# A change to a kernel

A Trainium2 kernel in Tile for eight cores. Each change is traced through the code before it is run; then its result is given, and at the end why.

## The inputs

From the reference program:

~~~python
kernel_name = 'mk_hybrid_d1_jaxref_r8_95f911'
~~~

The reference program's inputs, by name, type and shape, before any split over the cores:

~~~text
L0_attn_a_x: bfloat16 [2, 1024, 128]
L0_attn_a_W_kv_down: bfloat16 [128, 128]
L0_attn_a_W_k_up: bfloat16 [128, 128]
L0_attn_a_W_v_up: bfloat16 [128, 128]
L0_attn_a_W_q: bfloat16 [128, 128]
L0_attn_a_W_q_rope: bfloat16 [128, 32]
L0_attn_a_W_k_rope: bfloat16 [128, 32]
L0_attn_a_W_o: bfloat16 [128, 128]
L0_attn_b_qkv_weights: bfloat16 [128, 384]
L0_ffn_router_w: bfloat16 [8, 128]
L0_ffn_w1: bfloat16 [8, 128, 512]
L0_ffn_b1: bfloat16 [8, 512]
L0_ffn_w2: bfloat16 [8, 512, 128]
L0_ffn_b2: bfloat16 [8, 128]
~~~

## The kernel

This version passes the check below.

~~~python
import numpy as np
import ml_dtypes
from concourse import mybir
import concourse.bass as bass
BF = mybir.dt.bfloat16
F32 = mybir.dt.float32
AF = mybir.ActivationFunctionType
ALU = mybir.AluOpType
AX = mybir.AxisListType
EPS = 1e-5
CAP = 257
GROUPS = [list(range(8))]
def input_shard_spec():
    return {"L0_attn_a_x": ("core_a", None, None)}
def _bf(a):
    return np.ascontiguousarray(np.asarray(a, dtype=np.float32).astype(ml_dtypes.bfloat16))
def _constants():
    p = np.arange(128)
    ident = np.eye(128)
    s2 = np.zeros((128, 128))
    for a in range(2):
        for b in range(2):
            for r in range(32):
                s2[64 + 32 * a + r, 64 + 32 * b + r] = 1
    m127 = np.eye(128)
    m127[127, :] = -1
    m127[:, 127] = 0
    blk = (p[:, None] // 64 == p[None, :] // 64) * 1.0
    hma = np.where(p[:, None] < 64, (p[:, None] // 8 == np.arange(8)[None, :]), 1.0)
    hmb = (p[:, None] % 16 == np.arange(16)[None, :]) * 1.0
    cst = np.concatenate([ident, s2, m127, blk, hma, hmb], axis=1)
    inv = 1.0 / 10000.0 ** (np.arange(0, 32, 2, dtype=np.float32) / 32)
    inv = inv.astype(np.float32)
    f = np.concatenate([inv, inv])
    def table(t, head):
        ang = (t.astype(np.float32)[None, :] * f[:, None]).astype(np.float32)
        return np.concatenate([np.full((64, len(t)), head), np.cos(ang), np.sin(ang)], axis=0)
    kt = table(np.arange(1024), 1.0)
    m = np.arange(256)
    per_core = []
    for c in range(4):
        t = 128 * (m // 32) + 32 * c + m % 32
        mask = (p[:, None] <= 32 * c + np.arange(32)[None, :]) * 1.0
        pick = (p[:, None] < 16) * (p[:, None] % 8 == 2 * c + p[None, :] // 64) * 1.0
        own = (p[:, None] == 32 * c + np.arange(32)[None, :]) * 1.0
        per_core.append(np.concatenate([table(t, 0.0), mask, pick, own], axis=1))
    j = p % 64
    q = 1.0 / 64
    cf = np.stack([j * q, j * q**2 - q, -q + 0 * j, j * q**3 - q**2, -q**2 + 0 * j,
                   (p < 64) * q**3, (p >= 64) * q**3, (p == 0) * 1.0, (p == 64) * 1.0,
                   np.full(128, EPS), np.full(128, -0.5)] + [np.full(128, -0.5)] * 5, axis=1)
    return _bf(cst), _bf(kt), _bf(np.stack(per_core)), np.ascontiguousarray(cf.astype(np.float32))
def kernel(tc, ins, outs):
    nc = tc.nc
    x = ins["L0_attn_a_x"]
    out = outs[0]
    cst_np, kt_np, pc_np, cf_np = _constants()
    cst_d = nc.inline_tensor(cst_np, name="cst")
    kt_d = nc.inline_tensor(kt_np, name="ktab")
    pc_d = nc.inline_tensor(pc_np, name="percore")
    cf_d = nc.inline_tensor(cf_np, name="cf")
    pid = nc.partition_id()
    c = pid % 4
    r0 = (pid // 4) * 4
    with tc.sbuf_pool(name="sb", bufs=1) as sb, \
            tc.sbuf_pool(name="wk", bufs=2) as wk, \
            tc.psum_pool(name="big", bufs=2) as big, \
            tc.psum_pool(name="hp", bufs=2) as hp, \
            tc.psum_pool(name="sm", bufs=2) as sm, \
            tc.manual_schedule():
        def t(shape, dt, name):
            return sb.tile(shape, dt, name=name)
        def w(shape, dt, name, bufs=2):
            return wk.tile(shape, dt, name=name, bufs=bufs)
        def ps(shape, dt=F32):
            return sm.tile(shape, dt, name="ps")
        def ph(shape, dt=F32):
            return hp.tile(shape, dt, name="ph")
        def psbig(shape):
            return big.tile(shape, F32, name="pb")
        V, A, P, PE = nc.vector, nc.scalar, nc.gpsimd, nc.tensor
        xb = t([128, 8, 128], BF, "xb")
        xv = x[0].rearrange("(a p) d -> p a d", p=128)
        cst = t([128, 536], BF, "cst_s")
        wd = t([128, 128], BF, "wd")
        fr = t([128, 320], BF, "fr")
        wq = t([128, 160], BF, "wq")
        kt = t([128, 1024], BF, "kt")
        pc = t([128, 448], BF, "pc")
        cf = t([128, 16], F32, "cf")
        nc.sync.dma_start(out=xb[:, 0:4, :], in_=xv[:, 0:4, :])
        A.dma_start(out=wd[:], in_=ins["L0_attn_a_W_kv_down"][:, :])
        A.dma_start(out=cst[:], in_=cst_d[:, :])
        P.dma_start(out=wq[:, 0:128], in_=ins["L0_attn_a_W_q"][:, :])
        P.dma_start(out=wq[:, 128:160], in_=ins["L0_attn_a_W_q_rope"][:, :])
        A.dma_start(out=fr[:, 0:128], in_=ins["L0_attn_a_W_k_up"][:, :])
        A.dma_start(out=fr[:, 128:160], in_=ins["L0_attn_a_W_k_rope"][:, :])
        A.dma_start(out=fr[:, 192:320], in_=ins["L0_attn_a_W_v_up"][:, :])
        nc.sync.dma_start(out=pc[:], in_=pc_d[bass.ds(c, 1), :, :].rearrange("o p f -> p (o f)"))
        nc.sync.dma_start(out=xb[:, 4:8, :], in_=xv[:, 4:8, :])
        nc.sync.dma_start(out=kt[:, 0:512], in_=kt_d[:, 0:512])
        nc.sync.dma_start(out=kt[:, 512:1024], in_=kt_d[:, 512:1024])
        nc.sync.dma_start(out=cf[:], in_=cf_d[:, :])
        wo = t([128, 128], BF, "wo")
        nc.sync.dma_start(out=wo[:], in_=ins["L0_attn_a_W_o"][:, :])
        rw = t([8, 128], BF, "rw")
        nc.sync.dma_start(out=rw[:], in_=ins["L0_ffn_router_w"][:, :])
        w1 = t([128, 8, 512], BF, "w1")
        w1b = t([127, 8, 512], BF, "w1b")
        w1d = ins["L0_ffn_w1"]
        nc.sync.dma_start(out=w1[0:127, :, :], in_=w1d[:, 0:127, :].rearrange("e d h -> d e h"))
        nc.sync.dma_start(out=w1[127:128, :, :], in_=ins["L0_ffn_b1"][:, :].unsqueeze(0))
        nc.sync.dma_start(out=w1b[:], in_=w1d[:, 127:128, :].rearrange("e o h -> o e h").broadcast_to([127, 8, 512]))
        wqkv = t([128, 384], BF, "wqkv")
        nc.sync.dma_start(out=wqkv[:], in_=ins["L0_attn_b_qkv_weights"][:, :])
        w2 = t([128, 8, 4, 128], BF, "w2")
        nc.sync.dma_start(out=w2[:], in_=ins["L0_ffn_w2"][:, :, :].rearrange("e (k p) d -> p e k d", k=4))
        b2 = t([1, 8, 128], BF, "b2")
        nc.sync.dma_start(out=b2[:], in_=ins["L0_ffn_b2"][:, :].unsqueeze(0))
        ident, s2, m127, blk = (cst[:, 128 * i:128 * i + 128] for i in range(4))
        hmas, hmbs = cst[:, 512:520], cst[:, 520:536]
        mask, pick, own = pc[:, 256:288], pc[0:16, 288:416], pc[:, 416:448]
        wqa = t([128, 2, 128], BF, "wqa")
        wqr = t([128, 128], BF, "wqr")
        P.memset(wqa[:], 0.0)
        P.memset(wqr[:], 0.0)
        va = t([128, 8, 16, 9], BF, "va")
        P.memset(va[:, :, :, 8:9], 1.0)
        hma = t([128, 8, 128], BF, "hma")
        hmb = t([128, 16, 128], BF, "hmb")
        ones = t([128, 128], BF, "ones")
        onesf = t([128, 128], F32, "onesf")
        pt = [t([128, 4, 16, 128], BF, "pt0"), t([128, 8, 16, 128], BF, "pt1")]
        zf = [t([128, 128], BF, f"zf{i}") for i in range(2)]
        nh = t([128, 4], F32, "nh")
        V.memset(nh[:], -0.5)
        epst = t([128, 1], F32, "epst")
        V.memset(epst[:], EPS)
        dum = t([128, 1], F32, "dum")
        def rstd(mv, n, name):
            ve = w([128, n], F32, "ve" + name)
            V.tensor_scalar_add(ve[:], mv[:, :, 1], EPS)
            r = w([128, n], F32, "rs" + name)
            P.tensor_tensor(r[:], ve[:], nh[:, 0:n], ALU.pow)
            return r
        def stats(srcs, name):
            n = len(srcs)
            st = w([128, n, 6], F32, "st" + name)
            mv = w([128, n, 2], F32, "mv" + name)
            for a, s in enumerate(srcs):
                V.bn_stats(st[:, a, :], s)
            for a in range(n):
                V.bn_aggr(mv[:, a, :], st[:, a, :])
            return mv
        tp = ps([128, 128], BF)
        PE.transpose(tp[:], wd[:], ident)
        wdT = t([128, 128], BF, "wdT")
        A.copy(wdT[:], tp[:])
        P.tensor_copy(wqr[:, 64:96], wq[:, 128:160])
        P.tensor_copy(wqr[:, 112:128], wq[:, 128:144])
        P.tensor_copy(wqa[:, :, 0:64], wq[:, 0:128].rearrange("p (g f) -> p g f", g=2))
        P.tensor_copy(hma[:], hmas.unsqueeze(2).broadcast_to([128, 8, 128]))
        V.tensor_scalar_mul(wqr[:, 96:112], wq[:, 144:160], -1.0)
        A.activation(out=dum[:], in_=epst[:], func=AF.Sqrt)
        mv0 = stats([xb[:, a, :] for a in range(4)], "x")
        sd = w([128, 4], F32, "sd")
        A.activation(out=sd[:], in_=mv0[:, :, 1], func=AF.Sqrt, bias=epst[:])
        r0_ = w([128, 4], F32, "r0_")
        V.reciprocal(r0_[:], sd[:])
        A.activation(out=dum[:], in_=sd[:, 0:1], func=AF.Exp)
        P.tensor_scalar_mul(fr[:, 160:176], fr[:, 144:160], -1.0)
        P.tensor_copy(fr[:, 176:192], fr[:, 128:144])
        fp = ps([128, 320])
        PE.matmul(fp[:], lhsT=wdT[:], rhs=fr[:], start=True, stop=True)
        wka = t([128, 2, 128], BF, "wka")
        wva = t([128, 128], BF, "wva")
        A.copy(wka[:, :, 0:64], fp[:, 0:128].rearrange("p (g f) -> p g f", g=2))
        A.copy(wka[:, :, 64:128], fp[:, 128:192].unsqueeze(1).broadcast_to([128, 2, 64]))
        A.copy(wva[:], fp[:, 192:320])
        ztA = t([128, 1024], BF, "ztA")
        ka = t([128, 2, 1024], BF, "ka")
        zo = t([128, 2, 128], BF, "zo")
        qa = [t([128, 2, 8, 128], BF, f"qa{i}") for i in range(2)]
        zz = [t([128, 4, 128], BF, f"zz{q}") for q in range(2)]
        def z_norm(q, mv, r, a, eng):
            eng.tensor_scalar(zz[q][:, a, :], xb[:, 4 * q + a, :], mv[:, a, 0:1], r[:, a:a + 1], ALU.subtract, ALU.mult)
        def own_z(hf, eng_copy):
            tz = ph([128, 128])
            for i in range(4):
                PE.matmul(tz[:, 32 * i:32 * i + 32], lhsT=zz[hf][:, i, :], rhs=own, start=(i == 0), stop=(i == 3), skip_group_check=True)
            eng_copy(zo[:, hf, :], tz[:])
        def q_proj(hf):
            qp = ps([128, 128])
            PE.matmul(qp[:], lhsT=wqr[:], rhs=zo[:, hf, :], start=True, stop=True)
            pr = w([128, 128], BF, "pr")
            V.tensor_mul(pr[:], qp[:], pc[:, 128 * hf:128 * hf + 128])
            return pr
        def q_sum(hf, pr, eng_copy):
            qp2 = ps([128, 2, 128])
            for g in range(2):
                PE.matmul(qp2[:, g, :], lhsT=wqa[:, g, :], rhs=zo[:, hf, :], start=(g == 0), stop=False, skip_group_check=True)
            for g in range(2):
                PE.matmul(qp2[:, g, :], lhsT=s2, rhs=pr[:], start=False, stop=True, skip_group_check=True)
            qb = w([128, 2, 128], BF, "qb")
            eng_copy(qb[:], qp2[:])
            return qb
        def q_expand(hf, qb, g):
            V.tensor_mul(qa[hf][:, g], qb[:, g].unsqueeze(1).broadcast_to([128, 8, 128]), hma[:])
        def z_trans(q, eng_copy):
            tz = ps([128, 4, 128], BF)
            for a in range(4):
                PE.transpose(tz[:, a, :], zz[q][:, a, :], ident)
            eng_copy(ztA[:, 512 * q:512 * q + 512], tz[:].rearrange("p a f -> p (a f)"))
        def k_proj(q, g):
            kp = ph([128, 512])
            PE.matmul(kp[:], lhsT=wka[:, g, :], rhs=ztA[:, 512 * q:512 * q + 512], start=True, stop=True)
            V.tensor_mul(ka[:, g, 512 * q:512 * q + 512], kp[:], kt[:, 512 * q:512 * q + 512])
        def v_proj(q, eng_copy):
            vp = ph([128, 4, 128])
            for a in range(4):
                J = 4 * q + a
                PE.matmul(vp[:, a, :], lhsT=ztA[:, 128 * J:128 * J + 128], rhs=wva[:], start=True, stop=True)
            eng_copy(va[:, 4 * q:4 * q + 4, :, 0:8], vp[:].rearrange("p a (h f) -> p a h f", h=16))
        def drain(*gens):
            live = list(gens)
            while live:
                live = [g for g in live if next(g, StopIteration) is not StopIteration]
        for a in range(4):
            z_norm(0, mv0, r0_, a, V)
        own_z(0, V.tensor_copy)
        z_trans(0, A.copy)
        pr = q_proj(0)
        k_proj(0, 0)
        qb = q_sum(0, pr, A.copy)
        k_proj(0, 1)
        q_expand(0, qb, 0)
        q_expand(0, qb, 1)
        mv1 = stats([xb[:, 4 + a, :] for a in range(4)], "x")
        v_proj(0, A.copy)
        def pool_fills():
            for J, n in ((1, 32), (2, 64), (3, 96)):
                P.memset(pt[0][:, J, :, 0:n], 0.0)
            P.memset(ones[:], 1.0)
            P.memset(onesf[:], 1.0)
            for J, n in ((1, 32), (2, 64), (3, 96)):
                P.memset(pt[1][:, J + 4, :, 0:n], 0.0)
            for i in range(2):
                P.memset(zf[i][:, 127:128], 1.0)
        pool_fills()
        wqb = t([128, 128], BF, "wqb")
        wkb = t([128, 8, 2, 32], BF, "wkb")
        def pool_late():
            P.tensor_copy(hmb[:], hmbs.unsqueeze(2).broadcast_to([128, 16, 128]))
            P.tensor_copy(wqb[:].rearrange("d (b h) -> d b h", b=8), wqkv[:, 0:128].rearrange("d (h b) -> d b h", b=8))
            P.memset(wkb[:], 0.0)
            for par in range(2):
                P.tensor_copy(wkb[:, :, par, 16 * par:16 * par + 16], wqkv[:, 128:256].rearrange("d (h j) -> d j h", j=8))
        class Attn:
            def __init__(self, k_lhsT, q_rhs, scale, pre=None):
                self.k, self.q, self.scale, self.pre = k_lhsT, q_rhs, scale, pre
                self.units = []
                for hf in range(2):
                    b = 4 * hf
                    tri = [("p", b, 0), ("p", b, 2), ("p", b + 1, 2), ("s", b + 1, b + 3), ("p", b + 2, 2)]
                    full = [("p", J, il) for J in range(b) for il in (0, 2)]
                    done = [[], [b], [], [b + 1], [b + 2, b + 3]] + [[J] if il else [] for _, J, il in full]
                    for u, d in zip(tri + full, done):
                        self.units.append((hf, u, d))
                self.acc = [None, None]
                self.n = [0, 0]
            def front(self, idx):
                hf, (kind, J, o), _ = self.units[idx]
                P_ = pt[hf]
                if kind == "p":
                    s = psbig([128, 16, 64])
                    for g in range(2):
                        PE.matmul(s[:, 8 * g:8 * g + 8, :], lhsT=self.k(g, J), rhs=self.q(hf, g, 32 * o, 64), start=True, stop=True)
                    A.activation(out=P_[:, J, :, 32 * o:32 * o + 64], in_=s[:], func=AF.Exp, scale=self.scale)
                else:
                    s = psbig([128, 2, 16, 32])
                    for u, JJ in enumerate((J, o)):
                        il = JJ - 4 * hf
                        for g in range(2):
                            PE.matmul(s[:, u, 8 * g:8 * g + 8, :], lhsT=self.k(g, JJ), rhs=self.q(hf, g, 32 * il, 32), start=True, stop=True)
                    for u, JJ in enumerate((J, o)):
                        il = JJ - 4 * hf
                        A.activation(out=P_[:, JJ, :, 32 * il:32 * il + 32], in_=s[:, u], func=AF.Exp, scale=self.scale)
            def domask(self, idx):
                hf, (kind, J, o), _ = self.units[idx]
                for JJ, il in ([(J, o)] if kind == "p" else [(J, J - 4 * hf), (o, o - 4 * hf)]):
                    if JJ == 4 * hf + il:
                        sl = pt[hf][:, JJ, :, 32 * il:32 * il + 32]
                        V.tensor_mul(sl, sl, mask.unsqueeze(1).broadcast_to([128, 16, 32]))
            def back(self, idx):
                hf, _, dn = self.units[idx]
                nJ = 4 if hf == 0 else 8
                for J in dn:
                    if self.acc[hf] is None:
                        self.acc[hf] = ph([128, 16, 9])
                    acc = self.acc[hf]
                    first = self.n[hf] == 0
                    self.n[hf] += 1
                    for h in range(16):
                        PE.matmul(acc[:, h, :], lhsT=pt[hf][:, J, h, :], rhs=va[:, J, h, :], start=(first and h == 0), stop=(self.n[hf] == nJ), skip_group_check=True)
                return self.n[hf] == nJ and dn
            def run(self, sides, post):
                N = len(self.units)
                for idx in range(N):
                    self.front(idx)
                    sides[:] = [g for g in sides if next(g, StopIteration) is not StopIteration]
                    if idx:
                        self.domask(idx - 1)
                        if self.back(idx - 1):
                            sides.append(post(0))
                drain(*sides)
        rT = t([128, 8], BF, "rT")
        xr = [t([128, 128], F32, f"xr{i}") for i in range(2)]
        def router_weights():
            tpr = ps([128, 8], BF)
            PE.transpose(tpr[:], rw[:], ident[0:8, 0:8])
            rT0 = t([128, 8], BF, "rT0")
            V.tensor_copy(rT0[:], tpr[:])
            yield
            rp2 = ps([128, 8])
            PE.matmul(rp2[:], lhsT=m127, rhs=rT0[:], start=True, stop=True)
            V.tensor_copy(rT[:], rp2[:])
            yield
        def w1_prep():
            for e in range(8):
                V.tensor_sub(w1[0:127, e], w1[0:127, e], w1b[:, e])
                yield
        class Moe:
            def __init__(self, tag):
                self.tag = tag
                self.zT = [None, None]
                self.sc = t([128, 2, 8], F32, "sc" + tag)
                self.SCT = [t([16, 8, 128], BF, f"SCT{tag}{i}") for i in range(2)]
                self.s0 = t([128, 512], F32, "s0" + tag)
                self.y = [None, None]
                self.bc = [None, None]
            def front(self, hf, src):
                mv = stats([src[:]], "m")
                r = rstd(mv, 1, "m")
                V.tensor_scalar(zf[hf][:, 0:127], src[:, 0:127], mv[:, 0, 0:1], r[:, 0:1], ALU.subtract, ALU.mult)
                yield
                tz = ps([128, 128], BF)
                PE.transpose(tz[:], zf[hf][:], ident)
                self.zT[hf] = w([128, 128], BF, "zT")
                V.tensor_copy(self.zT[hf][:], tz[:])
                yield
                lp = ps([128, 8])
                PE.matmul(lp[:], lhsT=self.zT[hf][:], rhs=rT[:], start=True, stop=True)
                nm = w([128, 1], F32, "nm")
                V.tensor_reduce(nm[:], lp[:], axis=AX.X, op=ALU.max)
                V.tensor_scalar_mul(nm[:], nm[:], -0.5)
                th = w([128, 8], F32, "th")
                A.activation(out=th[:], in_=lp[:], func=AF.Tanh, scale=0.5, bias=nm[:])
                yield
                V.tensor_scalar(th[:], th[:], -1.0, 1.0, ALU.mult, ALU.add)
                V.reciprocal(th[:], th[:])
                ex = w([128, 8], F32, "ex")
                V.tensor_scalar(ex[:], th[:], 2.0, -1.0, ALU.mult, ALU.add)
                sm_ = w([128, 1], F32, "sm_")
                V.tensor_reduce(sm_[:], ex[:], axis=AX.X, op=ALU.add)
                V.reciprocal(sm_[:], sm_[:])
                sf = w([128, 8], F32, "sf")
                V.tensor_scalar_mul(sf[:], ex[:], sm_[:, 0:1])
                hl = w([128, 16], BF, "hl")
                V.tensor_copy(hl[:, 0:8], sf[:])
                V.tensor_sub(hl[:, 8:16], sf[:], hl[:, 0:8])
                tl = ps([16, 128], BF)
                PE.transpose(tl[:], hl[:], ident)
                hT = w([16, 128], BF, "hT")
                V.tensor_copy(hT[:], tl[:])
                with tc.collective(replica_groups=GROUPS, shared_outs=[self.SCT[hf][:]], sems=1) as cc:
                    inc = cc.remote_dma_broadcast_einops(self.SCT[hf][:], hT[:], remote_sem=cc.sems[0], repeat="R p f -> S p R f")
                    cc.wait_inc(cc.sems[0], inc, acquire=[self.SCT[hf][:]])
                V.tensor_add(self.sc[:, hf, :], hl[:, 0:8], hl[:, 8:16])
                yield
            def spread(self, hf):
                bc = ps([128, 4, 128])
                PE.matmul(bc[:], lhsT=pick, rhs=self.SCT[hf][:, bass.ds(r0, 4), :], start=True, stop=True)
                if hf == 0:
                    V.tensor_copy(self.s0[:], bc[:].rearrange("p a f -> p (a f)"))
                self.bc[hf] = bc
                yield
            def search(self):
                q = 1.0 / 64
                junk = w([128, 512], BF, "junk")
                junka = w([128, 512], BF, "junka")
                cand = cf[:, 0:1]
                lo = None
                for rnd in range(3):
                    cd = w([128, 1], F32, "cd")
                    ca = w([128, 1], F32, "ca")
                    A.activation(out=junka[:], in_=self.bc[1][:].rearrange("p a f -> p (a f)"), func=AF.Sign, scale=-1.0, bias=cand, accum_out=ca[:])
                    V.tensor_scalar(junk[:], self.s0[:], cand, None, ALU.is_ge, ALU.add, accum_out=cd[:])
                    ind = w([128, 1], BF if rnd < 2 else F32, f"ind{rnd // 2}")
                    V.scalar_tensor_tensor(ind[:], cd[:], 2.0, ca[:], ALU.mult, ALU.is_gt)
                    nn = ps([128, 2])
                    if rnd < 2:
                        PE.matmul(nn[:, 0:1], lhsT=blk, rhs=ind[:], start=True, stop=True)
                        base, dec = (cf[:, 1:2], cf[:, 2:3]) if rnd == 0 else (None, None)
                        cn = w([128, 1], F32, "cn")
                        if rnd == 0:
                            V.tensor_scalar(cn[:], nn[:, 0:1], q, cf[:, 1:2], ALU.mult, ALU.add)
                            lo = w([128, 2], F32, "lo1")
                            V.tensor_scalar(lo[:, 0:1], nn[:, 0:1], q, cf[:, 2:3], ALU.mult, ALU.add)
                            V.tensor_add(lo[:, 1:2], lo[:, 0:1], cf[:, 3:4])
                        else:
                            V.tensor_scalar(cn[:], nn[:, 0:1], q * q, lo[:, 1:2], ALU.mult, ALU.add)
                            lo2 = w([128, 1], F32, "lo2")
                            V.tensor_scalar(lo2[:], nn[:, 0:1], q * q, -q * q - q ** 3, ALU.mult, ALU.add)
                            V.tensor_add(lo2[:], lo2[:], lo[:, 0:1])
                            lp2 = w([128, 2], F32, "lp2")
                            V.tensor_scalar_mul(lp2[:], cf[:, 7:9], lo2[:, 0:1])
                        cand = cn[:, 0:1]
                        yield
                    else:
                        m2 = w([128, 2], F32, "m2")
                        V.tensor_scalar_mul(m2[:], cf[:, 5:7], ind[:, 0:1])
                        PE.matmul(nn[:], lhsT=onesf[:], rhs=lp2[:], start=True, stop=False)
                        PE.matmul(nn[:], lhsT=onesf[:], rhs=m2[:], start=False, stop=True)
                        tr = w([128, 2], F32, "tr")
                        V.tensor_copy(tr[:], nn[:])
                        yield
                TH = w([128, 8, 2], F32, "TH")
                with tc.collective(replica_groups=GROUPS, shared_outs=[TH[:]], sems=1) as cc:
                    inc = cc.remote_dma_broadcast_einops(TH[:], tr[:], remote_sem=cc.sems[0], repeat="R p f -> S p R f")
                    cc.wait_inc(cc.sems[0], inc, acquire=[TH[:]])
                self.gate = w([128, 2, 8], F32, "gate")
                thv = TH[:, bass.ds(r0, 4), :].rearrange("p r e -> p (r e)")
                V.tensor_tensor(self.gate[:], self.sc[:], thv.unsqueeze(1).broadcast_to([128, 2, 8]), ALU.is_ge)
                V.tensor_mul(self.gate[:], self.gate[:], self.sc[:])
                yield
            def ffn(self, hf):
                y = self.y[hf] = psbig([128, 8, 128])
                for q in range(2):
                    PE.matmul(y[:, 4 * q:4 * q + 4, :], lhsT=ones[0:1, :], rhs=b2[:, 4 * q:4 * q + 4, :], start=True, stop=False, skip_group_check=True)
                gs = {}
                def second(e):
                    for k in range(4):
                        PE.matmul(y[:, e, :], lhsT=gs[e][:, k, :], rhs=w2[:, e, k, :], start=False, stop=(e % 4 == 3 and k == 3), skip_group_check=True)
                for e in range(8):
                    h = ph([128, 4, 128])
                    for k in range(4):
                        PE.matmul(h[:, k, :], lhsT=w1[:, e, 128 * k:128 * k + 128], rhs=self.zT[hf][:], start=True, stop=True)
                    gs[e] = w([128, 4, 128], BF, "g", bufs=3)
                    A.activation(out=gs[e][:], in_=h[:], func=AF.Gelu)
                    if e:
                        second(e - 1)
                    yield
                second(7)
                yield
            def combine(self, hf, last=None):
                for e in range(8):
                    dst = last if (last is not None and e == 7) else xr[hf][:]
                    V.scalar_tensor_tensor(dst, self.y[hf][:, e, :], self.gate[:, hf, e:e + 1], xr[hf][:], ALU.mult, ALU.add)
        def layer(att, sides, normalize, tag):
            moe = Moe(tag)
            def post(hf):
                acc = att.acc[hf]
                rec = w([128, 16], F32, "rec")
                V.reciprocal(rec[:], acc[:, :, 8])
                yield from normalize(hf, acc, rec, moe)
                if hf == 0:
                    yield from moe.spread(0)
            att.run(sides, post)
            f0 = moe.ffn(0)
            next(f0)
            att.back(len(att.units) - 1)
            p1 = post(1)
            for g in (p1, f0) * 4:
                next(g, None)
            while next(p1, StopIteration) is not StopIteration:
                next(f0, None)
            f1 = moe.ffn(1)
            sp = moe.spread(1)
            next(f0, None)
            next(sp)
            next(f0, None)
            next(f1, None)
            drain(f0)
            next(f1, None)
            drain(sp)
            se = moe.search()
            for _ in range(4):
                next(se)
                next(f1, None)
                next(f1, None)
            drain(f1, se)
            return moe
        SCA = 1.0 / float(np.sqrt(40.0))
        attA = Attn(lambda g, J: ka[:, g, 128 * J:128 * J + 128], lambda hf, g, lo_, n: qa[hf][:, g, :, lo_:lo_ + n], SCA)
        def normA(hf, acc, rec, moe):
            ob = w([128, 16, 8], BF, "ob")
            V.tensor_mul(ob[:], acc[:, :, 0:8], rec[:].unsqueeze(2).broadcast_to([128, 16, 8]))
            yield
            to = ps([128, 128], BF)
            PE.transpose(to[:], ob[:].rearrange("p h f -> p (h f)"), ident)
            oT = w([128, 128], BF, "oT")
            V.tensor_copy(oT[:], to[:])
            yield
            x1 = ps([128, 128])
            for i in range(4):
                PE.matmul(x1[32 * i:32 * i + 32, :], lhsT=own, rhs=xb[:, 4 * hf + i, :], start=True, stop=False, skip_group_check=True)
            PE.matmul(x1[:], lhsT=oT[:], rhs=wo[:], start=False, stop=True, skip_group_check=True)
            V.tensor_copy(xr[hf][:], x1[:])
            yield from moe.front(hf, xr[hf])
        def startup_rest():
            r1 = rstd(mv1, 4, "x")
            for a in range(4):
                z_norm(1, mv1, r1, a, V)
            yield
            z_trans(1, A.copy)
            own_z(1, V.tensor_copy)
            yield
            k_proj(1, 0)
            pr1 = q_proj(1)
            yield
            k_proj(1, 1)
            qb1 = q_sum(1, pr1, V.tensor_copy)
            yield
            q_expand(1, qb1, 0)
            q_expand(1, qb1, 1)
            v_proj(1, A.copy)
            yield
            yield from router_weights()
            pool_late()
            yield from w1_prep()
        moeA = layer(attA, [startup_rest()], normA, "a")
        zbt = t([128, 2, 128], BF, "zbt")
        qB = [t([128, 16, 128], BF, f"qB{i}") for i in range(2)]
        zB = t([128, 1024], BF, "zB")
        zBv = zB[:].rearrange("d (h i c r) -> d h c i r", h=2, i=4, c=4)
        def to_b(hf):
            moeA.combine(hf)
            mv = stats([xr[hf][:]], "m")
            r = rstd(mv, 1, "m")
            zb = w([128, 128], BF, "zb")
            V.tensor_scalar(zb[:], xr[hf][:], mv[:, 0, 0:1], r[:, 0:1], ALU.subtract, ALU.mult)
            tz = ps([128, 128], BF)
            PE.transpose(tz[:], zb[:], ident)
            V.tensor_copy(zbt[:, hf, :], tz[:])
            zall = t([128, 8, 128], BF, f"zall{hf}")
            with tc.collective(replica_groups=GROUPS, shared_outs=[zall[:]], sems=1) as cc:
                inc = cc.remote_dma_broadcast_einops(zall[:], zbt[:, hf, :], remote_sem=cc.sems[0], repeat="R p f -> S p R f")
                cc.wait_inc(cc.sems[0], inc, acquire=[zall[:]])
            return zall
        def q_b(hf):
            qp = ps([128, 128])
            PE.matmul(qp[:], lhsT=wqb[:], rhs=zbt[:, hf, :], start=True, stop=True)
            qb = w([128, 128], BF, "qbB")
            A.copy(qb[:], qp[:])
            V.tensor_mul(qB[hf][:], qb[:].unsqueeze(1).broadcast_to([128, 16, 128]), hmb[:])
        def z_b(hf, zall):
            V.tensor_copy(zBv[:, hf], zall[:, bass.ds(r0, 4), :].rearrange("d c (i r) -> d c i r", i=4))
        za0 = to_b(0)
        za1 = to_b(1)
        q_b(0)
        z_b(0, za0)
        z_b(1, za1)
        zBb = zB[:].rearrange("d (j b) -> d b j", b=8)
        kB = t([128, 8, 128], BF, "kB")
        def k_b(J, eng_copy):
            kp = ps([128, 128])
            for b in range(8):
                PE.matmul(kp[32 * (b // 2):32 * (b // 2) + 32, :], lhsT=wkb[:, J, b % 2, :], rhs=zBb[:, b, :], start=(b % 2 == 0), stop=(b % 2 == 1), skip_group_check=True)
            eng_copy(kB[:, J, :], kp[:])
        def v_b(q, eng_copy):
            vp = ps([128, 4, 128])
            for a in range(4):
                J = 4 * q + a
                PE.matmul(vp[:, a, :], lhsT=zB[:, 128 * J:128 * J + 128], rhs=wqkv[:, 256:384], start=True, stop=True)
            eng_copy(va[:, 4 * q:4 * q + 4, :, 0:8], vp[:].rearrange("p a (h f) -> p a h f", h=16))
        def rest_b():
            k_b(1, V.tensor_copy)
            yield
            v_b(0, V.tensor_copy)
            yield
            k_b(2, V.tensor_copy)
            k_b(3, V.tensor_copy)
            yield
            q_b1()
            k_b(4, V.tensor_copy)
            yield
            k_b(5, V.tensor_copy)
            k_b(6, V.tensor_copy)
            yield
            k_b(7, V.tensor_copy)
            v_b(1, V.tensor_copy)
            yield
        def q_b1():
            qp = ps([128, 128])
            PE.matmul(qp[:], lhsT=wqb[:], rhs=zbt[:, 1, :], start=True, stop=True)
            qb = w([128, 128], BF, "qbB")
            V.tensor_copy(qb[:], qp[:])
            V.tensor_mul(qB[1][:], qb[:].unsqueeze(1).broadcast_to([128, 16, 128]), hmb[:])
        k_b(0, A.copy)
        SCB = 1.0 / float(np.sqrt(8.0))
        attB = Attn(lambda g, J: kB[:, J, :], lambda hf, g, lo_, n: qB[hf][:, 8 * g:8 * g + 8, lo_:lo_ + n], SCB)
        def normB(hf, acc, rec, moe):
            of = w([128, 16, 8], F32, "of")
            V.tensor_mul(of[:], acc[:, :, 0:8], rec[:].unsqueeze(2).broadcast_to([128, 16, 8]))
            V.tensor_add(xr[hf][:], xr[hf][:], of[:].rearrange("p h f -> p (h f)"))
            yield from moe.front(hf, xr[hf])
        moeB = layer(attB, [rest_b()], normB, "b")
        fo = t([128, 2, 128], BF, "fo")
        for hf in range(2):
            moeB.combine(hf, fo[:, hf, :])
            fin = t([128, 8, 128], BF, f"fin{hf}")
            with tc.collective(replica_groups=GROUPS, shared_outs=[fin[:]], sems=1) as cc:
                inc = cc.remote_dma_broadcast_einops(fin[:], fo[:, hf, :], remote_sem=cc.sems[0], repeat="R p f -> S p R f")
                cc.wait_inc(cc.sems[0], inc, acquire=[fin[:]])
            for i in range(4):
                for b in range(2):
                    dst = out[b, 512 * hf + 128 * i:512 * hf + 128 * i + 128, :].rearrange("(c r) d -> r c d", c=4)
                    eng = (nc.sync, nc.scalar)[b]
                    eng.dma_start(out=dst, in_=fin[32 * i:32 * i + 32, 4 * b:4 * b + 4, :])
~~~

## The check

Each version is built for the chip and then run in the instruction-level simulator with its race detector on. The run must end, and the outputs must be finite and agree with the reference within bounds. A version can fail by a data race, a semaphore race, a deadlock, NaN or inf, wrong values, a read of memory that it has not written, or a refusal by the build. The simulator fills memory that was never written with NaN and refuses most reads of bytes that still belong to an earlier tile. Tile gives a tile its slot at its first write; tiles of one tag take their slots in the order in which the code first writes them, while other ready work may be reordered; a deadlock over slots is found when the kernel is built.

## Change 1, to the kernel above

~~~diff
--- before.py
+++ after.py
@@ -91,13 +91,17 @@
         nc.sync.dma_start(out=xb[:, 0:4, :], in_=xv[:, 0:4, :])
         A.dma_start(out=wd[:], in_=ins["L0_attn_a_W_kv_down"][:, :])
         A.dma_start(out=cst[:], in_=cst_d[:, :])
+        epst = t([128, 1], F32, "epst")
+        V.memset(epst[:], EPS)
+        dum = t([128, 1], F32, "dum")
         P.dma_start(out=wq[:, 0:128], in_=ins["L0_attn_a_W_q"][:, :])
         P.dma_start(out=wq[:, 128:160], in_=ins["L0_attn_a_W_q_rope"][:, :])
         A.dma_start(out=fr[:, 0:128], in_=ins["L0_attn_a_W_k_up"][:, :])
+        A.activation(out=dum[:], in_=epst[:], func=AF.Sqrt)
         A.dma_start(out=fr[:, 128:160], in_=ins["L0_attn_a_W_k_rope"][:, :])
         A.dma_start(out=fr[:, 192:320], in_=ins["L0_attn_a_W_v_up"][:, :])
+        nc.sync.dma_start(out=xb[:, 4:8, :], in_=xv[:, 4:8, :])
         nc.sync.dma_start(out=pc[:], in_=pc_d[bass.ds(c, 1), :, :].rearrange("o p f -> p (o f)"))
-        nc.sync.dma_start(out=xb[:, 4:8, :], in_=xv[:, 4:8, :])
         nc.sync.dma_start(out=kt[:, 0:512], in_=kt_d[:, 0:512])
         nc.sync.dma_start(out=kt[:, 512:1024], in_=kt_d[:, 512:1024])
         nc.sync.dma_start(out=cf[:], in_=cf_d[:, :])
@@ -134,9 +138,6 @@
         zf = [t([128, 128], BF, f"zf{i}") for i in range(2)]
         nh = t([128, 4], F32, "nh")
         V.memset(nh[:], -0.5)
-        epst = t([128, 1], F32, "epst")
-        V.memset(epst[:], EPS)
-        dum = t([128, 1], F32, "dum")
         def rstd(mv, n, name):
             ve = w([128, n], F32, "ve" + name)
             V.tensor_scalar_add(ve[:], mv[:, :, 1], EPS)
@@ -161,15 +162,19 @@
         P.tensor_copy(wqa[:, :, 0:64], wq[:, 0:128].rearrange("p (g f) -> p g f", g=2))
         P.tensor_copy(hma[:], hmas.unsqueeze(2).broadcast_to([128, 8, 128]))
         V.tensor_scalar_mul(wqr[:, 96:112], wq[:, 144:160], -1.0)
-        A.activation(out=dum[:], in_=epst[:], func=AF.Sqrt)
-        mv0 = stats([xb[:, a, :] for a in range(4)], "x")
-        sd = w([128, 4], F32, "sd")
-        A.activation(out=sd[:], in_=mv0[:, :, 1], func=AF.Sqrt, bias=epst[:])
+        mvs, rs_ = [], []
+        for q in range(2):
+            mv = stats([xb[:, 4 * q + a, :] for a in range(4)], f"x{q}")
+            sd = w([128, 4], F32, f"sd{q}")
+            A.activation(out=sd[:], in_=mv[:, :, 1], func=AF.Sqrt, bias=epst[:])
+            mvs.append(mv)
+            if q == 0:
+                sd0 = sd
         r0_ = w([128, 4], F32, "r0_")
-        V.reciprocal(r0_[:], sd[:])
-        A.activation(out=dum[:], in_=sd[:, 0:1], func=AF.Exp)
+        V.reciprocal(r0_[:], sd0[:])
         P.tensor_scalar_mul(fr[:, 160:176], fr[:, 144:160], -1.0)
         P.tensor_copy(fr[:, 176:192], fr[:, 128:144])
+        A.activation(out=dum[:], in_=sd[:, 0:1], func=AF.Exp)
         fp = ps([128, 320])
         PE.matmul(fp[:], lhsT=wdT[:], rhs=fr[:], start=True, stop=True)
         wka = t([128, 2, 128], BF, "wka")
@@ -204,8 +209,18 @@
             qb = w([128, 2, 128], BF, "qb")
             eng_copy(qb[:], qp2[:])
             return qb
-        def q_expand(hf, qb, g):
-            V.tensor_mul(qa[hf][:, g], qb[:, g].unsqueeze(1).broadcast_to([128, 8, 128]), hma[:])
+        def q_expand(hf, qb, u, g=None):
+            for gg in (range(2) if g is None else (g,)):
+                V.tensor_mul(qa[hf][:, gg, :, 64 * u:64 * u + 64], qb[:, gg, 64 * u:64 * u + 64].unsqueeze(1).broadcast_to([128, 8, 64]), hma[:, :, 0:64])
+        def k_first():
+            kp = ph([128, 2, 128])
+            for g in range(2):
+                PE.matmul(kp[:, g, :], lhsT=wka[:, g, :], rhs=ztA[:, 0:128], start=True, stop=True)
+            V.tensor_mul(ka[:, :, 0:128], kp[:], kt[:, 0:128].unsqueeze(1).broadcast_to([128, 2, 128]))
+        def k_rest(g):
+            kp = ph([128, 384])
+            PE.matmul(kp[:], lhsT=wka[:, g, :], rhs=ztA[:, 128:512], start=True, stop=True)
+            V.tensor_mul(ka[:, g, 128:512], kp[:], kt[:, 128:512])
         def z_trans(q, eng_copy):
             tz = ps([128, 4, 128], BF)
             for a in range(4):
@@ -226,17 +241,17 @@
             while live:
                 live = [g for g in live if next(g, StopIteration) is not StopIteration]
         for a in range(4):
-            z_norm(0, mv0, r0_, a, V)
+            z_norm(0, mvs[0], r0_, a, V)
         own_z(0, V.tensor_copy)
         z_trans(0, A.copy)
         pr = q_proj(0)
-        k_proj(0, 0)
+        r1_ = w([128, 4], F32, "r1_")
+        V.reciprocal(r1_[:], sd[:])
         qb = q_sum(0, pr, A.copy)
-        k_proj(0, 1)
+        k_first()
         q_expand(0, qb, 0)
-        q_expand(0, qb, 1)
-        mv1 = stats([xb[:, 4 + a, :] for a in range(4)], "x")
-        v_proj(0, A.copy)
+        z_norm(1, mvs[1], r1_, 0, V)
+        z_norm(1, mvs[1], r1_, 1, V)
         def pool_fills():
             for J, n in ((1, 32), (2, 64), (3, 96)):
                 P.memset(pt[0][:, J, :, 0:n], 0.0)
@@ -310,8 +325,8 @@
                     sides[:] = [g for g in sides if next(g, StopIteration) is not StopIteration]
                     if idx:
                         self.domask(idx - 1)
-                        if self.back(idx - 1):
-                            sides.append(post(0))
+                    if idx > 1 and self.back(idx - 2):
+                        sides.append(post(0))
                 drain(*sides)
         rT = t([128, 8], BF, "rT")
         xr = [t([128, 128], F32, f"xr{i}") for i in range(2)]
@@ -445,11 +460,14 @@
                     h = ph([128, 4, 128])
                     for k in range(4):
                         PE.matmul(h[:, k, :], lhsT=w1[:, e, 128 * k:128 * k + 128], rhs=self.zT[hf][:], start=True, stop=True)
-                    gs[e] = w([128, 4, 128], BF, "g", bufs=3)
+                    gs[e] = w([128, 4, 128], BF, "g", bufs=4)
                     A.activation(out=gs[e][:], in_=h[:], func=AF.Gelu)
-                    if e:
-                        second(e - 1)
                     yield
+                    if e > 1:
+                        second(e - 2)
+                        yield
+                second(6)
+                yield
                 second(7)
                 yield
             def combine(self, hf, last=None):
@@ -468,6 +486,7 @@
             att.run(sides, post)
             f0 = moe.ffn(0)
             next(f0)
+            att.back(len(att.units) - 2)
             att.back(len(att.units) - 1)
             p1 = post(1)
             for g in (p1, f0) * 4:
@@ -508,10 +527,14 @@
             V.tensor_copy(xr[hf][:], x1[:])
             yield from moe.front(hf, xr[hf])
         def startup_rest():
-            r1 = rstd(mv1, 4, "x")
-            for a in range(4):
-                z_norm(1, mv1, r1, a, V)
-            yield
+            q_expand(0, qb, 1)
+            k_rest(0)
+            yield
+            k_rest(1)
+            z_norm(1, mvs[1], r1_, 2, V)
+            v_proj(0, A.copy)
+            yield
+            z_norm(1, mvs[1], r1_, 3, V)
             z_trans(1, A.copy)
             own_z(1, V.tensor_copy)
             yield
~~~

### Trace

1. Hunks in order.
- Loads: `epst`, `dum` and their memset move up; a Sqrt activation now sits between ACT DMAs; the `xb[:, 4:8]` load precedes `pc`.
- The old `epst`/`dum` block is removed.
- Statistics: a loop over `q` fills `mvs`, with tags `stx0/1`, `mvx0/1` and `sd0/1`; `sd0` is kept; the Exp activation moves lower.
- `q_expand` becomes `(hf, qb, u, g=None)` and writes columns `64*u:64*u+64` of `qa[hf]`; new `k_first` and `k_rest` use tag `ph`.
- Start-up: `r1_` is added, `k_first` and one `q_expand` replace two `k_proj` calls and two expands, and two `z_norm(1, ...)` calls are added; `v_proj(0)` leaves this place.
- `run`: `back` lags by two units.
- `ffn`: tag `g` gets 4 buffers, `second` lags by two, and there are more yields.
- `layer`: an added `att.back(len(att.units) - 2)`.
- `startup_rest`: two stages come in ahead of `z_trans(1, ...)`, in place of one normalisation stage.

2. `epst` and `dum`. Who writes `epst` before the Sqrt? `V.memset(epst[:], EPS)` stands above `A.activation(out=dum[:], in_=epst[:], func=AF.Sqrt)`, and Tile orders the two engines by that dependency. The later `bias=epst[:]` uses the same tile. Closed.

3. Statistics. For q=0 the sources are `xb[:, 0:4]`, for q=1 `xb[:, 4:8]`; both loads are issued above. After the loop `sd` names `sd1` and `sd0` names the first. `V.reciprocal(r0_[:], sd0[:])` pairs with `mvs[0]`, and `V.reciprocal(r1_[:], sd[:])` pairs with `mvs[1]`. The Exp activation reads `sd[:, 0:1]`, which the q=1 Sqrt has written. `r1_` is written before `z_norm(1, mvs[1], r1_, 0, V)`. Names are right.

4. `q_expand` shapes. The output is [128, 8, 64], `qb[:, gg, 64*u:64*u+64]` broadcasts to [128, 8, 64], and `hma[:, :, 0:64]` matches. `hma` is constant along its last axis, so using columns 0:64 for u=1 gives the same values.

5. `k_first` writes [128, 2, 128] F32, 1024 bytes, inside one 2 KiB bank. Its two groups each use `start=True` on disjoint columns, and nothing accumulates after, so clearing the written-bits costs nothing; the Trainium skill's PSUM page says a `first_mm` clears bits and not data. `k_rest` takes 1536 bytes. Together they cover `ka[:, g, 0:512]`. The two-input DVE multiplies have one PSUM input each, which is legal.

6. Attention units. For `hf == 0`, `b = 0`, so `full` is empty and `tri` gives five: units 0 to 4. For `hf == 1`, `b = 4`: `tri` gives units 5 to 9, and `full` gives 4*2 = 8, units 10 to 17. N = 18. Unit 5 is `(1, ("p", 4, 0), [])`.

7. The shifted `back`. At idx 2 `back(0)` has an empty list. At idx 3 `back(1)` uses J=0, both halves of which units 0 and 1 have written. At idx 6 `back(4)` reaches n=4 and appends `post(0)`. In the last trip, idx 17, `back(15)` runs; `layer` then calls `back(16)` with an empty list and `back(17)` with [3], reaching 8. No unit is skipped or repeated. `domask` runs through unit 16; unit 17 is off the diagonal.

8. Does `ph`, with two slots, starve? `acc[0]` opens at idx 3 and is read at the first step of `post(0)`, at idx 7; `acc[1]` opens with `back(6)` at idx 8. Between, the side projections use the other slot, each evacuated right after its matmuls. No cycle appears.

9. Side stages against `front`. In `run`, `self.front(idx)` comes before the line that steps `sides`, so stage n (from 1) is written after `front(n-1)` and before `front(n)`.
- Before the loop: `ka[:, :, 0:128]` and `qa[0]` columns 0:64. `front(0)` reads exactly these.
- Stage 1: `qa[0]` columns 64:128 and `ka[:, 0, 128:512]`. `front(1)` reads J=0 and columns 64:128; present.
- Stage 2: `k_rest(1)`, `z_norm` of block 2, `v_proj(0)`. `front(2)` reads J=1; present. `va` blocks 0 to 3 exist before `back(1)`.
- Stage 3: `z_norm` of block 3, `z_trans(1)`, `own_z(1)`. All four `zz[1]` blocks are written by then.
- Stage 4: `k_proj(1, 0)`, `q_proj(1)`.
- Stage 5: `k_proj(1, 1)`, `q_sum(1, ...)`.
- Stage 6: `q_expand(1, qb1, 0)`, `q_expand(1, qb1, 1)`, `v_proj(1)`.

10. Is `qa[1]` written when unit 5 needs it? `front(5)` issues `rhs=self.q(hf, g, 32 * o, 64)` with hf=1, o=0, which is `qa[1][:, g, :, 0:64]`. Stages 1 to 5 have run after fronts 0 to 4. Stage 6 is the only writer of `qa[1]`, and it runs at idx 5 after `self.front(idx)`. Before the change the normalisation was stage 1, `z_trans` stage 2, and the expands stage 5, run at idx 4, so the write just preceded `front(5)`. The change has one more stage, and the slack was zero.

11. Could dependency tracking or reordering rescue this? Dependencies follow the order in which the code traces accesses; the later write becomes a write after the read, so it is held behind the read. `qa` tiles come from `t(...)`, no memset touches them, and no earlier write to `qa[1]` exists. The matmuls for J=4 take operand bytes that nothing has written. `ka[:, :, 512:640]`, the other operand, is present from stages 4 and 5.

12. Remaining places. In `ffn`, three `g` tiles of one half plus one of the other fit 4 slots, and `second(6)`, `second(7)` complete the eight experts. `rest_b` keeps its stages, so layer B's fronts find `kB` and `qB`: block 4 and `q_b1` arrive at stage 4, before `front(5)`. `search` and its collectives are unchanged.

13. Weighing. The one fault is the read of `qa[1][:, :, :, 0:64]` by `front(5)` in layer A ahead of its first write, fixed by program order and so met on every schedule. NaN scores would be its consequence, but the read of unwritten memory comes first. The forecast is a failure by a read of memory that was never written.

Verdict before the run: it reads memory that it has not written, or goes out of bounds (chance of passing: 3 in 100).

### Result

The version read memory that it had not written, or went out of bounds.

~~~text
concourse.bass_interp.WorkerFailure: Worker process crashed during simulation: 1 (exit code 1), 2 (exit code 1), 3 (exit code 1), 4 (exit code 1), 5 (exit code 1), 6 (exit code 1), 7 (exit code 1), 8 (exit code 1)
Worker 1 raised RuntimeError: Attempt to read data for sbuf tensor qa1_223 (id: 49) accessed memory that's uninitialized
(The other workers' errors are in this exception's `raised`, and on stderr.)
~~~

## Trying a fix

Steps 9 and 10 found it: the message's `qa1_223` is `qa[1]`, and its uninitialized bytes are columns 0:64 that `front(5)` reads before stage 6 expands them. A repair can put that expansion in stage 5, after `q_sum`; columns 64:128 may stay in stage 6.

~~~diff
--- before.py
+++ after.py
@@ -544,6 +544,6 @@
             k_proj(1, 1)
             qb1 = q_sum(1, pr1, V.tensor_copy)
-            yield
             q_expand(1, qb1, 0)
+            yield
             q_expand(1, qb1, 1)
             v_proj(1, A.copy)
~~~

Stage 5 then runs at idx 4 and writes columns 0:64 before `front(5)`; stage 6 writes columns 64:128 at idx 5, before `front(6)`. `v_proj(1)` still precedes `back(6)` at idx 8. No tile or stage is added. The remaining risk is a fault hidden until now in the lagged `second`; in the four `g` buffers three live tiles of one half and one of the other just fit, so a pass is likely. Chance of passing: 90 in 100.

The patched version passed the check.

The run confirms that the first half of the expansion in stage 5 is early enough for `front(5)` and the second half in stage 6 for `front(6)`; the patched version was not run on a chip. It cures the fault by moving the `yield` from before the first expand to after it, so the number of stages stays the same, and it keeps the rest of the change. No further place needs mending. The other hunks passed together; none was tested alone.

## Why change 1 failed

The rule comes from the code of `run` and from the simulator's refusal of bytes never written: a side stage must be stepped in an earlier trip than the `front` that reads its result. Before the change both expands were the fifth stage, one trip ahead of their first reader.

A chip would be harmed: the write comes later in program order, so no dependency makes the matmul wait for it, and the scores would use whatever SBUF held.

The trace in hindsight. Step 10 decided it, and it holds. The patched version's pass also bears out, in the simulator, what steps 7, 8 and 12 closed: the lagged `back`, the two `ph` slots and the four `g` buffers all remain in it unchanged.

To carry over. When work is added to a generator stepped once per loop trip, recount the trip of each later stage against the first trip that reads what it writes, noting whether the read is issued before or after the step.
